# Two-layer graph network with edge attention and a weighted graph convolution

A Trainium2 kernel in raw Bass, and a series of changes to it. Each change is traced through the code, then its result is given.

The kernel counts edges per node block with one-hot matmuls and scatters their rows, grouped by source, to the DRAM table `rows_s`. `project` builds the node tables in sets of seven blocks of 128 nodes: ScalarE copies a set, TensorE transposes it and multiplies each block into its own PSUM bank, and ScalarE and VectorE split the result into three bf16 parts in `c.lut` while the sync queue stores another part to DRAM. The edge passes work on groups of four tiles, look up source values by one-hot matmuls against `c.lut`, and fetch target values by indirect DMA. Buffers rotate over two or four slots, and counting semaphores order the engines inside each `nc.Block()`.

## The inputs

The reference program's inputs, by name, type and shape:

~~~text
x: float32 [6250, 128]
src: int32 [206250]
dst: int32 [206250]
edge_attr_70: float32 [206250, 70]
L0_gnn_Wf: float32 [449, 128]
L0_gnn_bf: float32 [128]
L0_gnn_Wq: float32 [128, 128]
L0_gnn_Wk: float32 [128, 128]
L0_gnn_Wa: float32 [128, 1]
L0_gnn_Wu: float32 [128, 128]
L0_gnn_bu: float32 [128]
L1_gnn_mlp_w1: float32 [256, 64]
L1_gnn_mlp_b1: float32 [64]
L1_gnn_mlp_w2: float32 [64, 1]
L1_gnn_mlp_b2: float32 [1]
L1_gnn_conv_w: float32 [128, 128]
L1_gnn_conv_b: float32 [128]
~~~

## The kernel

This version passes the check below. Parts that the changes do not touch are left out, as marked.

~~~python
import numpy as np
from contextlib import ExitStack
import concourse.bass as bass
from concourse import mybir
f32 = mybir.dt.float32
bf16 = mybir.dt.bfloat16
i32 = mybir.dt.int32
ALU = mybir.AluOpType
ACT = mybir.ActivationFunctionType
AX = mybir.AxisListType
P = 128
G = 4
U = 2
UB = 4
FIRST = 4
SET = 7
UNIT = (2, 4)
FAR = 1 << 20
EPS = 1e-5
SRC_1, DST_LO, DST_HI, DST, DROW = 65, 66, 67, 68, 69
META = 5
class Plan:
# ... lines 23 to 37 left out
def gnn(nc, x, src, dst, edge_attr, Wf, bf, Wq, Wk, Wa, Wu, bu, w1, b1, w2, b2, conv_w, conv_b, out):
# ... lines 39 to 52 left out
    c.rows_s = nc.dram_tensor("rows_by_source", [pl.rows[0] + nb * UNIT[0] * P, attr], f32).ap()
    c.rows_d = nc.dram_tensor("messages_by_target", [pl.rows[1] + nb * UNIT[1] * P, ZW], f32).ap()
    c.tab_b = nc.dram_tensor("table_b", [nb * P, d], f32).ap()
    c.tab_q = nc.dram_tensor("table_q", [nb * P, hid], f32).ap()
    c.blk_dram = nc.dram_tensor("block_of_unit", [2, pl.map], i32).ap()
    ctx = ExitStack()
    with ctx:
        def sb(name, shape, dt=f32):
            return ctx.enter_context(nc.sbuf_tensor(name, shape, dt))
# ... lines 62 to 99 left out
        c.weights_in = ctx.enter_context(nc.semaphore("weights_in"))
        with nc.sbuf_tensor("fill_s", [P, G, attr], f32) as c.fill_s, nc.sbuf_tensor("fill_d", [P, G, ZW], f32) as c.fill_d:
# ... lines 102 to 105 left out
        with nc.sbuf_tensor("lut0", [P, nb * 3 * AGW], bf16) as c.lut:
# ... lines 107 to 119 left out
class Scope:
    def __init__(self, nc, tag):
        self.nc, self.tag, self.ctx = nc, tag, ExitStack()
# ... lines 123 to 126 left out
    def sb(self, name, shape, dt=f32):
        return self.ctx.enter_context(self.nc.sbuf_tensor(f"{self.tag}_{name}", shape, dt))
    def bank(self, name, banks=1, dt=f32):
        return self.ctx.enter_context(self.nc.psum_tensor(f"{self.tag}_{name}", [P, banks * 2048 // mybir.dt.size(dt)], dt))
    def sem(self, name):
        return self.ctx.enter_context(self.nc.semaphore(f"{self.tag}_{name}"))
    def sems(self, names):
        return [self.sem(n) for n in names.split()]
def setup_phase(nc, c):
    pl, nb, d, hid, ef, attr = c.pl, c.nb, c.d, c.hid, c.ef, c.attr
    with Scope(nc, "setup") as s:
# ... lines 138 to 140 left out
        with nc.Block() as block:
            @block.gpsimd
            def _(pool):
                nc.gpsimd.iota(c.iota_i[:, :], pattern=[[1, P]], base=0, channel_multiplier=0).then_inc(s_iota, 1)
                nc.gpsimd.iota(c.part_i[:, :], pattern=[[0, 1]], base=0, channel_multiplier=1).then_inc(s_iota, 1)
                nc.gpsimd.iota(c.unit_i[:, :], pattern=[[1, pl.map // P]], base=0,
                               channel_multiplier=pl.map // P).then_inc(s_iota, 1)
            @block.vector
            def _(dve):
# ... lines 150 to 155 left out
                v.memset(fill_d[:, :, d:d + 1], -1.0).then_inc(s_fill, 1)
                v.memset(c.ones[:, :], 1.0).then_inc(s_const, 1)
                v.memset(c.ones_b[:, :], 1.0).then_inc(s_const, 1)
                v.memset(c.zeros[:, :], 0.0).then_inc(s_const, 1)
# ... lines 160 to 190 left out
def sort_phase(nc, c):
    pl, nb, attr = c.pl, c.nb, c.attr
    C = pl.cols
    whole = pl.full * P
    with Scope(nc, "sort") as s:
# ... lines 196 to 210 left out
        NT = pl.map // P
# ... lines 212 to 217 left out
        SLOTS = 4
# ... lines 219 to 232 left out
        with nc.Block() as block:
            @block.sync
            def _(sp):
                sp.wait_ge(s_pad, 1)
                for k, key in enumerate((c.src, c.dst)):
                    sp.dma_start(ends[:, k, 0:pl.full], key[0:whole].rearrange("(p r) -> p r", p=P)).then_inc(s_ends, 16)
                    sp.dma_start(ends[0:pl.rest, k, pl.full:pl.full + 1],
                                 key[whole:].rearrange("(p r) -> p r", r=1)).then_inc(s_ends, 16)
                sp.wait_ge(s_bot, 1)
                for k in range(2):
                    sp.dma_start(c.blk_dram[k, :].rearrange("(p r) -> p r", p=P), bot_i[:, k, :]).then_inc(s_blkw, 16)
                sp.wait_ge(s_blkw, 32)
                sp.dma_start(c.blk[0:1, :, :], c.blk_dram.rearrange("(a k) r -> a k r", a=1)).then_inc(s_blkr, 16)
                sp.wait_ge(s_blkr, 16)
            @block.vector
            def _(dve):
                v = nc.vector
                v.memset(ends[:, :, :], nb * P).then_inc(s_pad, 1)
                v.memset(edge[:, :, :, :], 0.0).then_inc(s_pad, 1)
                v.memset(c.accd[:, c.LAST, :], 0.0).then_inc(s_pad, 1)
                dve.wait_ge(s_ends, 64)
                n = 0
# ... lines 255 to 318 left out
            def _(act):
                n = 0
                for k in range(2):
                    view = (c.rows_s, c.rows_d)[k][0:pl.rows[k], :].rearrange("(g p r) n -> g p (r n)", p=P, r=G)
                    for g in range(-(-pl.e // (UNIT[k] * P)) * UNIT[k] // G, pl.groups[k]):
                        act.dma_start(view[g, :, :], fills[k][:, :, :].rearrange("p r n -> p (r n)")).then_inc(s_tails, 16)
                        n += 1
                act.wait_ge(s_tails, 16 * n)
            @block.tensor
            def _(pe):
                pe.wait_ge(s_cnt, 2 * nb + 2)
                nc.tensor.matmul(pre[0][:, :, 0:nb], c.ones[:, :], count[:, :, :], start=True, stop=True).then_inc(s_tot, 1)
        (row_cast, rank_a, rank_b, run_ready, hot_ready, prefix_ready, row_bits_b, row_bits_c, row_bits_e, row_ready,
         fields_ready, filled_s, x_in, pool_step) = s.sems(
# ... lines 333 to 338 left out
        LAST = groups - 1
        assert pl.peeled == G - 1
        with nc.Block() as block:
            attr_v = c.edge_attr[0:whole, :].rearrange("(p r) n -> p (r n)", p=P)
            @block.sync
            def _(sp):
                fill_padding(sp, c, 0, 0, half_blocks, "sp_last_run", filled_s)
                def body(at):
                    q = at.slot(SLOTS)
                    wait(sp, edge_done[q], at.uses(SLOTS, 0, -1) * (16 * G))
                    if at.last:
                        sp.dma_start(edge[:, q, 0:pl.peeled, :].rearrange("p g n -> p (g n)"),
                                     attr_v[:, LAST * G * attr:]).then_inc(edge_in[q], 16)
                        sp.dma_start(edge[0:pl.rest, q, pl.peeled, :], c.edge_attr[whole:, :]).then_inc(edge_in[q], 16)
                    else:
                        sp.dma_start(edge[:, q, :, :].rearrange("p g n -> p (g n)"),
                                     attr_v[:, bass.ds(at.g() * (G * attr), G * attr)]).then_inc(edge_in[q], 16)
                run_groups(sp, groups, 0, body, peel=1)
            @block.vector
            def _(dve):
# ... lines 359 to 368 left out
                def rows(at):
# ... lines 370 to 372 left out
                    v.tensor_tensor(rank[:, u, :, :, :], pre[u][:, :, :].rearrange("p k (g b) -> p k g b", b=nb),
                                    run[:, :, :].unsqueeze(2).to_broadcast([P, 2, G, nb]), ALU.add).then_inc(rank_a, 1)
                    dve.wait_ge(rank_a, at.g(1))
                    v.tensor_tensor(run[:, :, :], run[:, :, :], add[u][:, :, :], ALU.add).then_inc(run_ready, 1)
# ... lines 377 to 411 left out
            def _(pe):
                t = nc.tensor
                def body(at):
                    u = at.slot(U)
                    pe.wait_ge(hot_ready, at.g(1))
                    wait(pe, run_ready, at.g(1 - U))
                    t.matmul(pre[u][:, :, :], c.earlier_b[:, :], hot[:, u, :, :], start=True, stop=False)
                    for k in range(1, G):
                        t.matmul(pre[u][:, :, k * nb:], c.ones_b[:, :], hot[:, u, :, 0:(G - k) * nb],
                                 start=False, stop=(k == G - 1))
                    for k in range(G):
                        last = t.matmul(add[u][:, :, :], c.ones_b[:, :], hot[:, u, :, k * nb:(k + 1) * nb],
                                        start=(k == 0), stop=(k == G - 1))
                    last.then_inc(prefix_ready, 1)
                run_groups(pe, groups, 0, body)
            @block.scalar
            def _(act):
                fill_padding(act, c, 0, half_blocks, nb, "act_last_run", filled_s)
                x_loads = load_x(c, act, c.accd, x_in)
                def body(at):
                    q = at.slot(SLOTS)
                    act.wait_ge(edge_in[q], at.uses(SLOTS) * 16 + (16 if at.last else 0))
                    nc.scalar.activation(edge[:, q, :, SRC_1:DST],
                                         lo[:, :, at.tiles()].rearrange("p f g -> p g f"), ACT.Copy)
                    nc.scalar.activation(edge_i[:, q, :, DST], ends[:, 1, at.tiles()], ACT.Copy)
                    act.wait_ge(row_ready, at.g(1))
                    nc.scalar.activation(edge_i[:, q, :, DROW], row_i[:, q, 1, :], ACT.Copy).then_inc(fields_ready, 1)
                run_groups(act, groups, 0, body, peel=1)
                act.wait_ge(c.weights_in, 16 * c.weight_loads)
                act.wait_ge(x_in, x_loads)
            @block.gpsimd
            def _(pool):
                limit = pool.to_reg(pl.rows[0] - 1)
                pool.wait_ge(filled_s, nb * 16)
                def body(at):
                    q = at.slot(SLOTS)
                    pool.wait_ge(fields_ready, at.g(1))
                    pool.sem_inc(pool_step, 1)
                    for j in range(G):
                        nc.gpsimd.indirect_dma_start(
                            c.rows_s[0:pl.rows[0], :], bass.IndirectOffsetOnAxis(row_i[:, q, 0, j:j + 1], 0), edge[:, q, j, :], None,
                            bounds_check=limit, oob_is_err=False).then_inc(edge_done[q], 16)
                run_groups(pool, groups, 0, body)
                for q in range(SLOTS):
                    pool.wait_ge(edge_done[q], -(-(groups - q) // SLOTS) * 16 * G)
# ... lines 457 to 491 left out
def wait(eng, sem, value):
    if not isinstance(value, int) or value > 0:
        eng.wait_ge(sem, value)
def load_x(c, eng, dest, sem):
    whole = c.LAST * P
    step = 12
    x_v = c.x[0:whole, :].rearrange("(b p) n -> p b n", p=P)
    for b in range(0, c.LAST, step):
        eng.dma_start(dest[:, b:b + step, :], x_v[:, b:b + step, :]).then_inc(sem, 16)
    eng.dma_start(dest[0:c.pl.tail, c.LAST, :], c.x[whole:, :]).then_inc(sem, 16)
    return 16 * (-(-c.LAST // step) + 1)
def normalise(nc, c, tag, x):
    nb, d = c.nb, c.d
    with Scope(nc, f"norm{tag}") as s:
# ... lines 506 to 508 left out
        with nc.Block() as block:
            @block.vector
            def _(dve):
                v = nc.vector
                n = 0
                def link(ins):
                    nonlocal n
                    n += 1
                    ins.then_inc(s_step, 1)
                    dve.wait_ge(s_step, n)
                mean, var, rstd = c.stat[:, 0, :], c.stat[:, 1, :], c.stat[:, 2, :]
                link(v.tensor_reduce(mean, x, AX.X, ALU.add))
                link(v.tensor_scalar(mean, mean, 1.0 / d, None, ALU.mult))
                link(v.tensor_tensor(c.hn[:, :, :], x, wide(mean), ALU.subtract))
                link(v.tensor_tensor(c.accd, c.hn[:, :, :], c.hn[:, :, :], ALU.mult))
                v.tensor_reduce(var, c.accd, AX.X, ALU.add).then_inc(s_var, 1)
                dve.wait_ge(s_std, 1)
                link(v.reciprocal(rstd, var))
                v.scalar_tensor_tensor(c.hn[:, :, :], c.hn[:, :, :], 0.0, wide(rstd), ALU.max,
                                       ALU.mult).then_inc(s_step, 1)
                dve.wait_ge(s_step, n + 1)
            @block.scalar
            def _(act):
                var = c.stat[:, 1, :]
                act.wait_ge(s_var, 1)
                nc.scalar.activation(var, var, ACT.Sqrt, bias=c.eps_t[:, 0:1], scale=1.0 / d).then_inc(s_std, 1)
def project(nc, c, tag, products, take_act, take_dve, end_dve=None, store=None):
    nb, d = c.nb, c.d
    assert nb % SET == 0
    last = nb // SET - 1
    HALVES = ((0, 4), (4, SET))
    with Scope(nc, f"project{tag}") as s:
        copy = s.sb("copy", [P, SET, d])
        turned_sb = s.sb("turned_sb", [P, SET * P])
        ps_t = s.bank("ps_t")
        ps_n = [s.bank(f"ps_n{p}") for p in range(SET)]
        s.rest = s.sb("rest", [P, SET, 256])
        s.keep = s.sb("keep", [P, SET, d])
        (copied, turned, turned_copied, projected, s.kept, s.taken, s.step, out0, out1) = s.sems(
            "copied turned turned_copied projected kept taken step out0 out1")
        s.out = (out0, out1)
        with nc.Block() as block:
            def run(eng, before, body):
                if before is not None:
                    before(0, 0)
                with eng.Fori(0, last) as i:
                    body(i, False)
                body(last, True)
            @block.scalar
            def _(act):
                act.sem_inc(out0, 16)
                act.sem_inc(out1, 16)
                def copy_step(i, k):
                    if not (isinstance(i, int) and i + k == 0):
                        act.wait_ge(turned, (i + k) * 2)
                    nc.scalar.activation(copy[:, :, :], c.hn[:, bass.ds(i * SET + k * SET, SET), :], ACT.Copy).then_inc(copied, 1)
                def evacuate(i, k):
                    if not (isinstance(i, int) and i + k == 0):
                        act.wait_ge(projected, (i + k) * SET)
                    for h, (a, b) in enumerate(HALVES):
                        act.wait_ge(turned, (i + k) * 2 + (h + 1))
                        nc.scalar.activation(turned_sb[:, a * P:b * P], ps_t[:, 0:(b - a) * P], ACT.Copy).then_inc(turned_copied, 1)
                def before(i, k):
                    copy_step(i, k)
                    evacuate(i, k)
                def body(i, is_last):
                    for p in range(SET):
                        if take_act is not None:
                            act.wait_ge(projected, i * SET + (p + 1))
                            take_act(s, act, i, p, ps_n[p])
                        if p == 1 and not is_last:
                            copy_step(i, 1)
                    if not is_last:
                        evacuate(i, 1)
                run(act, before, body)
            @block.tensor
            def _(pe):
                pe.sem_inc(s.taken, SET)
                pe.sem_inc(s.kept, SET)
                def turn_step(i, k):
                    pe.wait_ge(copied, i + (k + 1))
                    for h, (a, b) in enumerate(HALVES):
                        if not (isinstance(i, int) and i + k == 0 and h == 0):
                            pe.wait_ge(turned_copied, (i + k) * 2 + h)
                        for p in range(a, b):
                            ins = nc.tensor.transpose(ps_t[:, (p - a) * P:(p - a + 1) * P], copy[:, p, :], c.ident[:, :])
                        ins.then_inc(turned, 1)
                def body(i, is_last):
                    for p in range(SET):
                        pe.wait_ge(turned_copied, i * 2 + (1 if p < HALVES[0][1] else 2))
                        pe.wait_ge(s.taken, i * SET + (p + 1))
                        if take_act is not None:
                            pe.wait_ge(s.kept, i * SET + (p + 1))
                        def matmul(a, b, weights, start=True, stop=True, lhsT=turned_sb[:, p * P:(p + 1) * P]):
                            return nc.tensor.matmul(ps_n[p][:, a:b], lhsT, weights, start=start, stop=stop)
                        products(matmul).then_inc(projected, 1)
                    if not is_last:
                        turn_step(i, 1)
                run(pe, turn_step, body)
            @block.vector
            def _(dve):
                def body(i, is_last):
                    for p in range(SET):
                        if take_act is not None:
                            dve.wait_ge(s.kept, i * SET + (p + 1 + SET))
                        else:
                            dve.wait_ge(projected, i * SET + (p + 1))
                        take_dve(s, dve, i, p, ps_n[p])
                    if end_dve is not None:
                        end_dve(s, dve, i)
                run(dve, None, body)
            @block.sync
            def _(sp):
                if store is not None:
                    def body(i, is_last):
                        for h, (a, b) in enumerate(HALVES):
                            sp.wait_ge(s.kept, i * SET + (b + SET))
                            store(s, sp, i, a, b).then_inc(s.out[h], 16)
                    run(sp, None, body)
                    for sem in s.out:
                        sp.wait_ge(sem, 16 * (last + 2))
def store_free(s, act, i, p):
    if p in (0, 4):
        act.wait_ge(s.out[p // 4], i * 16 + 16)
def split_step(s, dve, i, table, width):
    v = s.nc.vector
    blocks = bass.ds(i * SET, SET)
    rest = s.rest[:, :, 0:width]
    dve.wait_ge(s.taken, i * SET + 2 * SET)
    v.tensor_copy(table[:, blocks, 1, :], rest).then_inc(s.step, 1)
    dve.wait_ge(s.step, i * 2 + 1)
    v.tensor_tensor(table[:, blocks, 2, :], rest, table[:, blocks, 1, :], ALU.subtract).then_inc(s.step, 1)
    dve.wait_ge(s.step, i * 2 + 2)
def layer0_nodes(nc, c):
    nb, d = c.nb, c.d
    normalise(nc, c, "0", c.accd)
    with Scope(nc, "fold") as s:
        ps_w = s.bank("ps_w")
        s_w, s_turn, s_m = s.sems("s_w s_turn s_m")
        with nc.Block() as block:
            @block.tensor
            def _(pe):
                nc.tensor.transpose(ps_w[:, 0:P], c.wq[:, :], c.ident[:, :])
                nc.tensor.transpose(ps_w[:, P:2 * P], c.wk[:, :], c.ident[:, :]).then_inc(s_turn, 1)
                pe.wait_ge(s_w, 4)
                nc.tensor.matmul(ps_w[:, 2 * P:3 * P], c.wqkT[:, 0, :], c.wqkT[:, 1, :], start=True,
                                 stop=True).then_inc(s_m, 1)
            @block.vector
            def _(dve):
                v = nc.vector
                v.tensor_scalar(c.bias_f[:, :], c.bias_f[:, :], 1.0, None, ALU.add)
                v.tensor_tensor(c.wnode[:, 0:d], c.wf[:, 0, :], c.wf[:, 2, :], ALU.add).then_inc(s_w, 1)
                v.tensor_tensor(c.wnode[:, 2 * d:3 * d], c.wf[:, 1, :], c.wf[:, 2, :], ALU.subtract).then_inc(s_w, 1)
                dve.wait_ge(s_turn, 1)
                v.tensor_scalar(c.wqkT[:, 0, :], ps_w[:, 0:P], c.wa[:, 0:1], float(d) ** -0.5, ALU.mult,
                                ALU.mult).then_inc(s_w, 1)
                v.tensor_copy(c.wqkT[:, 1, :], ps_w[:, P:2 * P]).then_inc(s_w, 1)
                dve.wait_ge(s_m, 1)
                v.tensor_copy(c.wnode[:, d:2 * d], ps_w[:, 2 * P:3 * P]).then_inc(s_w, 1)
                dve.wait_ge(s_w, 5)
    table = c.lut[:, :].rearrange("p (b k n) -> p b k n", k=3, n=c.AGW)
    def products(matmul):
        matmul(0, 3 * d, c.wnode[:, :], stop=False)
        return matmul(0, d, c.bias_f[0:1, :], start=False, lhsT=c.ones[0:1, :])
    def take_act(s, act, i, p, ps):
        store_free(s, act, i, p)
        nc.scalar.activation(s.keep[:, p, :], ps[:, 2 * d:3 * d], ACT.Copy)
        nc.scalar.activation(table[:, bass.ds(i * SET + p, 1), 0, :], ps[:, 0:2 * d].unsqueeze(1), ACT.Copy).then_inc(s.kept, 1)
    def take_dve(s, dve, i, p, ps):
        nc.vector.tensor_tensor(s.rest[:, p:p + 1, :], ps[:, 0:2 * d].unsqueeze(1), table[:, bass.ds(i * SET + p, 1), 0, :],
                                ALU.subtract).then_inc(s.taken, 1)
    def end_dve(s, dve, i):
        split_step(s, dve, i, table, 2 * d)
    def store(s, sp, i, a, b):
        return sp.dma_start(c.tab_b.rearrange("(b p) n -> p b n", p=P)[:, bass.ds(i * SET + a, b - a), :], s.keep[:, a:b, :])
    project(nc, c, "0", products, take_act, take_dve, end_dve, store)
def load_blocks(eng, c, key, at, ahead, regs):
    n = len(regs)
    eng.load(regs, c.blk[0:1, key, bass.ds(at.g(ahead) * n, n)])
    return [eng.snap(r, min_val=0, max_val=c.nb - 1) for r in regs]
def source_hots(c, out, at, ahead):
    for j in range(G):
        last = c.nc.vector.tensor_scalar(out[:, j, :], c.iota1_b[:, :], c.meta[:, at.tile(j, ahead), 0],
                                         None, ALU.is_equal)
    return last
def turn(c, ps, hot):
    for j in range(G):
        last = c.nc.tensor.transpose(ps[:, j * P:(j + 1) * P], hot[:, j, :], c.ident_b[:, :])
    return last
def group_rows(rows, at):
    view = rows.rearrange("(g p r) n -> g p (r n)", p=P, r=G)
    return view[bass.ds(at.g(), 1), :, :].rearrange("a p n -> (a p) n")
def layer0_edges(nc, c):
    pl, nb, d, ef, attr = c.pl, c.nb, c.d, c.ef, c.attr
    ZW, AGW = c.ZW, c.AGW
    groups = pl.groups[0]
    PER = G // UNIT[0]
    with Scope(nc, "layer0") as s:
# ... lines 707 to 732 left out
        with nc.Block() as block:
            @block.sync
            def _(sp):
                def body(at):
                    q = at.slot(4)
                    wait(sp, attr_turned, at.g(1 - 4))
                    wait(sp, fields_ready, at.g(1 - 4))
                    wait(sp, pre_ready, at.g(1 - 4))
                    sp.dma_start(row[:, q, :, :].rearrange("p g n -> p (g n)"), group_rows(c.rows_s[0:pl.rows[0], :], at)).then_inc(row_in[q], 16)
                run_groups(sp, groups, 0, body)
            @block.gpsimd
            def _(pool):
                limit = pool.to_reg(pl.n - 1)
                def body(at):
                    q = at.slot(4)
                    pool.wait_ge(row_in[q], at.uses(4) * 16)
                    wait(pool, pre_ready, at.g(1 - 4))
                    pool.sem_inc(gather_step, 1)
                    for j in range(G):
                        nc.gpsimd.indirect_dma_start(
                            bt[:, q, j, :], None, c.tab_b[0:pl.n, :],
                            bass.IndirectOffsetOnAxis(row_i[:, q, j, DST:DST + 1], 0),
                            bounds_check=limit, oob_is_err=False).then_inc(b_in[q], 16)
                run_groups(pool, groups, 0, body)
            @block.scalar
            def _(act):
# ... lines 759 to 765 left out
                def evacuate_hot(at, ahead):
                    act.wait_ge(turned, at.g(ahead + 1))
                    wait(act, g_ready, at.g(ahead + 1 - 2))
                    a.activation(hot_t[:, at.slot(2, ahead), :], ps_hot[:, :], ACT.Copy).then_inc(hot_t_ready, 1)
# ... lines 770 to 798 left out
            def _(dve):
# ... lines 800 to 841 left out
                def body(at):
                    if at.has(0):
                        blocks = load_blocks(dve, c, 0, at, 0, regs)
                    def between(step):
                        if step == 0 and at.has(5):
                            sources(at, 5)
# ... lines 848 to 865 left out
            def _(pe):
# ... lines 867 to 875 left out
                def turn_hot(at, ahead):
# ... lines 877 to 879 left out
                    for j in range(G):
                        last = t_.transpose(ps_hot[:, j * P:(j + 1) * P], hot[:, q, j, :], c.ident[:, :])
                    last.then_inc(turned, 1)
                def look_up(at, ahead):
                    t = at.slot(2, ahead)
# ... lines 885 to 888 left out
                    def matmul(out, j, k, start, stop, part):
                        return t_.matmul(out, hot_t[:, t, j * P:(j + 1) * P],
                                         c.lut[:, bass.ds(blocks[j // UNIT[0]] * (3 * AGW) + (k * AGW + part * d), d)],
                                         start=start, stop=stop)
                    for j in range(G):
                        for k in range(3):
                            matmul(ps_a[t][:, j, :], j, k, k == 0, False, 0)
                        last = t_.matmul(ps_a[t][:, j, :], attr_t[:, t, j * P:(j + 1) * P], c.w4[:, :],
                                         start=False, stop=True)
                    last.then_inc(a_ready, 1)
                    wait(pe, prod_ready, at.g(ahead + 1 - 2))
# ... lines 900 to 903 left out
                def sum_up(at, ahead):
                    t, q = at.slot(2, ahead), at.slot(4, ahead)
                    pe.wait_ge(z_ready, at.g(ahead + 1))
                    wait(pe, added, at.g(ahead + 1 - 2) * PER + 1 if at.groups is None or at.u + ahead >= 2 else 0)
                    for j in range(G):
                        b, k = j // UNIT[0], j % UNIT[0]
                        last = t_.matmul(ps_sum[t][:, b * ZW:(b + 1) * ZW], hot[:, q, j, :], z[:, t, j, :],
                                         start=(k == 0), stop=(k == UNIT[0] - 1))
                    last.then_inc(sums_ready, 1)
                def body(at):
                    if at.has(5):
                        turn_attr(at, 5)
                    if at.has(1):
                        sum_up(at, 1)
                    if at.has(4):
                        look_up(at, 4)
                    if at.has(5):
                        turn_hot(at, 5)
                run_groups(pe, groups, 5, body)
def layer0_update(nc, c):
    nb, d, hid = c.nb, c.d, c.hid
    with Scope(nc, "update") as s:
        s_step, s_exp, s_x = s.sems("s_step s_exp s_x")
        with nc.Block() as block:
            @block.scalar
            def _(act):
                nc.scalar.activation(c.stat[:, 3, :], c.acc3[:, :, d], ACT.Exp, scale=-1.0).then_inc(s_exp, 1)
            @block.sync
            def _(sp):
                sp.wait_ge(s_step, 1)
                sp.wait_ge(s_x, load_x(c, sp, c.xn, s_x))
            @block.vector
            def _(dve):
                v = nc.vector
                v.memset(c.xn[:, c.LAST, :], 0.0).then_inc(s_step, 1)
                dve.wait_ge(s_exp, 1)
                v.tensor_tensor(c.acc3[:, :, 0:d], c.acc3[:, :, 0:d],
                                c.stat[:, 3, :].unsqueeze(2).to_broadcast([P, nb, d]), ALU.mult).then_inc(s_step, 1)
                dve.wait_ge(s_step, 2)
                v.tensor_tensor(c.hn[:, :, :], c.hn[:, :, :], c.acc3[:, :, 0:d], ALU.add).then_inc(s_step, 1)
                dve.wait_ge(s_step, 3)
    def product(matmul):
        matmul(0, d, c.wu[:, :], stop=False)
        return matmul(0, d, c.bias_u[0:1, :], start=False, lhsT=c.ones[0:1, :])
    def add_x(s, dve, i, p, ps):
        b = bass.ds(i * SET + p, 1)
        nc.vector.tensor_tensor(c.xn[:, b, :], c.xn[:, b, :], ps[:, 0:d].unsqueeze(1), ALU.add).then_inc(s.taken, 1)
    project(nc, c, "u", product, None, add_x)
    normalise(nc, c, "1", c.xn[:, :, :])
    table = c.lut[:, 0:c.X_AT].rearrange("p (b k n) -> p b k n", k=3, n=hid)
    def products(matmul):
        matmul(0, 2 * hid + d, c.wnode1[:, :], stop=False)
        return matmul(0, hid, c.bias_1[0:1, :], start=False, lhsT=c.ones[0:1, :])
    def take_act(s, act, i, p, ps):
        store_free(s, act, i, p)
        nc.scalar.activation(s.keep[:, p, 0:hid], ps[:, hid:2 * hid], ACT.Copy)
        nc.scalar.activation(table[:, bass.ds(i * SET + p, 1), 0, :], ps[:, 0:hid].unsqueeze(1), ACT.Copy).then_inc(s.kept, 1)
    def take_dve(s, dve, i, p, ps):
        nc.vector.tensor_tensor(s.rest[:, p:p + 1, 0:hid], ps[:, 0:hid].unsqueeze(1), table[:, bass.ds(i * SET + p, 1), 0, :],
                                ALU.subtract)
        nc.vector.tensor_copy(c.hn[:, bass.ds(i * SET + p, 1), :], ps[:, 2 * hid:2 * hid + d].unsqueeze(1)).then_inc(s.taken, 1)
    def end_dve(s, dve, i):
        split_step(s, dve, i, table, hid)
    def store(s, sp, i, a, b):
        return sp.dma_start(c.tab_q.rearrange("(b p) n -> p b n", p=P)[:, bass.ds(i * SET + a, b - a), :],
                            s.keep[:, a:b, 0:hid])
    project(nc, c, "1", products, take_act, take_dve, end_dve, store)
def weights_pass(nc, c):
    pl, nb, d, hid = c.pl, c.nb, c.d, c.hid
    groups = pl.groups[0]
    PER = G // UNIT[0]
    with Scope(nc, "weights") as s:
        want = s.sb("want", [P, 4, G], i32)
        hot = s.sb("hot", [P, 2, G, P], bf16)
        hot_t = s.sb("hot_t", [P, 2, G * P], bf16)
        qt = s.sb("qt", [P, 4, G, hid])
        pre = s.sb("pre", [P, 2, G, hid])
        act_h = s.sb("act_h", [P, 2, G, hid])
        c.fill_d = s.sb("fill_d", [P, G, c.ZW])
        half_tanh = s.sb("half_tanh", [P, 2, G])
        weight = s.sb("weight", [P, 2, G])
        b2_half = s.sb("b2_half", [P, 1])
        hot_lo = s.sb("hot_lo", [P, 2, G, P])
# ... lines 987 to 990 left out
        q_in = [s.sem(f"q_in{q}") for q in range(4)]
        (filled_d, fill_ready, half_ready, hot_ready, turned, hot_t_ready, want_ready, p_ready, pre_ready, gelu_ready, prod_ready,
         logit_ready, tanh_ready, weight_ready, hi_ready, summed, sigmoid_ready, gather_step) = s.sems(
            "filled_d fill_ready half_ready hot_ready turned hot_t_ready want_ready p_ready pre_ready gelu_ready prod_ready "
            "logit_ready tanh_ready weight_ready hi_ready summed sigmoid_ready gather_step")
        with nc.Block() as block:
            @block.sync
            def _(sp):
                sp.wait_ge(fill_ready, 2)
                fill_padding(sp, c, 1, 0, nb, "sp_last_run_d", filled_d)
                sp.wait_ge(filled_d, nb * 16)
            @block.gpsimd
            def _(pool):
                limit = pool.to_reg(pl.n - 1)
                def body(at):
                    q = at.slot(4)
                    pool.wait_ge(want_ready, at.g(1))
                    wait(pool, pre_ready, at.g(1 - 4))
                    pool.sem_inc(gather_step, 1)
                    for j in range(G):
                        nc.gpsimd.indirect_dma_start(
                            qt[:, q, j, :], None, c.tab_q[0:pl.n, :],
                            bass.IndirectOffsetOnAxis(want[:, q, j:j + 1], 0),
                            bounds_check=limit, oob_is_err=False).then_inc(q_in[q], 16)
                run_groups(pool, groups, 0, body)
            @block.scalar
            def _(act):
                a = nc.scalar
                def body(at):
# ... lines 1020 to 1028 left out
                    if at.has(4):
                        act.wait_ge(turned, at.g(5))
                        wait(act, p_ready, at.g(5 - 2))
                        a.activation(hot_t[:, at.slot(2, 4), :], ps_hot[:, 0:G * P], ACT.Copy).then_inc(hot_t_ready, 1)
# ... lines 1033 to 1041 left out
            def _(dve):
# ... lines 1043 to 1057 left out
                def hots(at, ahead):
                    wait(dve, turned, at.g(ahead + 1 - 2))
                    source_hots(c, hot[:, at.slot(2, ahead), :, :], at, ahead).then_inc(hot_ready, 1)
                def target_hots(at):
# ... lines 1062 to 1067 left out
                    for j in range(G):
                        v.tensor_scalar(hot_lo[:, t, j, :], c.iota[:, :], c.meta[:, at.tile(j), 1], None, ALU.is_equal)
                    dve.wait_ge(hi_ready, at.g(0) * 2 + 1)
                    dve.wait_ge(weight_ready, at.g(1))
                    v.tensor_tensor(hot_hi[:, t, :, :], hot_hi[:, t, :, :],
                                    weight[:, t, :].unsqueeze(2).to_broadcast([P, G, nb]), ALU.mult).then_inc(hi_ready, 1)
                def body(at):
                    if at.has(2):
# ... lines 1076 to 1091 left out
            def _(pe):
                t_ = nc.tensor
                regs = [pe.alloc_register(f"pe_w_blk{j}") for j in range(PER)]
                def turn_group(at, ahead):
                    pe.wait_ge(hot_ready, at.g(ahead + 1))
                    wait(pe, hot_t_ready, at.g(ahead))
                    turn(c, ps_hot, hot[:, at.slot(2, ahead), :, :]).then_inc(turned, 1)
                def look_up(at, ahead):
                    t = at.slot(2, ahead)
# ... lines 1101 to 1123 left out
                run_groups(pe, groups, 4, body)
                t_.matmul(ps_deg[:, 0:nb], c.zeros[:, :], c.zeros[:, 0:nb], start=False, stop=True).then_inc(summed, 1)
def scale_nodes(nc, c):
    nb, d = c.nb, c.d
    with Scope(nc, "scale") as s:
        s_step, s_root = s.sems("s_step s_root")
        with nc.Block() as block:
            @block.vector
            def _(dve):
                v = nc.vector
                n = 0
                def link(ins):
                    nonlocal n
                    n += 1
                    ins.then_inc(s_step, 1)
                    dve.wait_ge(s_step, n)
                dve.wait_ge(s_root, 1)
                link(v.reciprocal(c.dinv[:, :], c.stat[:, 1, :]))
                link(v.tensor_tensor(c.hn[:, :, :], c.hn[:, :, :], c.dinv[:, :].unsqueeze(2).to_broadcast([P, nb, d]), ALU.mult))
                x_lut = c.lut[:, c.X_AT:c.X_AT + nb * 3 * d].rearrange("p (b k n) -> p b k n", k=3, n=d)
                link(v.tensor_copy(x_lut[:, :, 0, :], c.hn[:, :, :]))
                link(v.tensor_tensor(c.accd, c.hn[:, :, :], x_lut[:, :, 0, :], ALU.subtract))
                link(v.tensor_copy(x_lut[:, :, 1, :], c.accd))
                link(v.tensor_tensor(x_lut[:, :, 2, :], c.accd, x_lut[:, :, 1, :], ALU.subtract))
            @block.scalar
            def _(act):
                nc.scalar.activation(c.stat[:, 1, :], c.stat[:, 0, :], ACT.Sqrt).then_inc(s_root, 1)
                act.wait_ge(s_root, 1)
def message_pass(nc, c):
    pl, nb, d = c.pl, c.nb, c.d
    ZW = c.ZW
    groups = pl.groups[0]
    PER = G // UNIT[0]
    with Scope(nc, "message") as s:
# ... lines 1158 to 1166 left out
        with nc.Block() as block:
            @block.gpsimd
            def _(pool):
                limit = pool.to_reg(pl.rows[1] - 1)
                def body(at):
                    q = at.slot(4)
                    pool.wait_ge(want_ready, at.g(1))
                    pool.wait_ge(msg_ready, at.g(1))
                    pool.sem_inc(scatter_step, 1)
                    for j in range(G):
                        nc.gpsimd.indirect_dma_start(
                            c.rows_d[0:pl.rows[1], :], bass.IndirectOffsetOnAxis(want[:, q, j:j + 1], 0), msg[:, q, j, :], None,
                            bounds_check=limit, oob_is_err=False).then_inc(sent[q], 16)
                run_groups(pool, groups, 0, body)
                for q in range(4):
                    pool.wait_ge(sent[q], -(-(groups - q) // 4) * 16 * G)
            @block.scalar
            def _(act):
                a = nc.scalar
                def body(at):
                    if at.has(2):
                        act.wait_ge(turned, at.g(3))
                        wait(act, x_ready, at.g(3 - 2))
                        a.activation(hot_t[:, at.slot(2, 2), :], ps_hot[:, 0:G * P], ACT.Copy).then_inc(hot_t_ready, 1)
                    if at.has(0):
                        q = at.slot(4)
                        wait(act, sent[q], at.uses(4, 0, -1) * (16 * G))
                        a.activation(msg[:, q, :, d], c.meta[:, at.tiles(), 1], ACT.Copy)
                        a.activation(want[:, q, :], c.where[:, 1, at.tiles()], ACT.Copy).then_inc(want_ready, 1)
                run_groups(act, groups, 2, body)
            @block.vector
            def _(dve):
                v = nc.vector
                def body(at):
                    if at.has(3):
                        wait(dve, turned, at.g(4 - 2))
                        source_hots(c, hot[:, at.slot(2, 3), :, :], at, 3).then_inc(hot_ready, 1)
                    if at.has(0):
                        q = at.slot(4)
                        dve.wait_ge(x_ready, at.g(1))
                        wait(dve, sent[q], at.uses(4, 0, -1) * (16 * G))
                        v.tensor_tensor(msg[:, q, :, 0:d], ps_x[at.slot(2)],
                                        c.ew[:, at.tiles()].unsqueeze(2).to_broadcast([P, G, d]), ALU.mult).then_inc(msg_ready, 1)
                run_groups(dve, groups, 3, body)
            @block.tensor
            def _(pe):
                t_ = nc.tensor
                regs = [pe.alloc_register(f"pe_m_blk{j}") for j in range(PER)]
                def body(at):
# ... lines 1216 to 1226 left out
                    if at.has(2):
                        pe.wait_ge(hot_ready, at.g(3))
                        wait(pe, hot_t_ready, at.g(2))
                        turn(c, ps_hot, hot[:, at.slot(2, 2), :, :]).then_inc(turned, 1)
                run_groups(pe, groups, 2, body)
def target_pass(nc, c):
# ... lines 1233 to 1243 left out
            def _(sp):
                def body(at):
                    q = at.slot(4)
                    wait(sp, sums_ready, at.g(1 - 4))
                    sp.dma_start(msg[:, q, :, :].rearrange("p g n -> p (g n)"), group_rows(c.rows_d[0:pl.rows[1], :], at)).then_inc(msg_in[q], 16)
                run_groups(sp, groups, 0, body)
# ... lines 1250 to 1271 left out
            def _(pe):
                t_ = nc.tensor
                def body(at):
                    q = at.slot(4)
                    pe.wait_ge(hot_ready, at.g(1))
                    if at.has(-4):
                        pe.wait_ge(added, at.g(2 - 4))
                    for j in range(G):
                        last = t_.matmul(ps[q][:, 0:d], hot[:, q, j, :], msg[:, q, j, 0:d], start=(j == 0), stop=(j == G - 1))
                    last.then_inc(sums_ready, 1)
                run_groups(pe, groups, 0, body)
def finish(nc, c):
    nb, d, pl = c.nb, c.d, c.pl
    with Scope(nc, "finish") as s:
        s_step, s_out = s.sems("s_step s_out")
        with nc.Block() as block:
            @block.vector
            def _(dve):
                v = nc.vector
                v.tensor_tensor(c.xn[:, :, :], c.xn[:, :, :],
                                c.bias_c[:, :].unsqueeze(1).to_broadcast([P, nb, d]), ALU.add)
                v.tensor_tensor(c.accd, c.accd, c.hn[:, :, :], ALU.add).then_inc(s_step, 1)
                dve.wait_ge(s_step, 1)
                v.tensor_tensor(c.accd, c.accd, c.dinv[:, :].unsqueeze(2).to_broadcast([P, nb, d]), ALU.mult).then_inc(s_step, 1)
                dve.wait_ge(s_step, 2)
                v.tensor_tensor(c.accd, c.accd, c.xn[:, :, :], ALU.add).then_inc(s_step, 1)
            @block.sync
            def _(sp):
                whole = c.LAST * P
                sp.wait_ge(s_step, 3)
                sp.dma_start(c.out[0:whole, :].rearrange("(b p) n -> p b n", p=P), c.accd[:, 0:c.LAST, :]).then_inc(s_out, 16)
                sp.dma_start(c.out[whole:, :], c.accd[0:pl.tail, c.LAST, :]).then_inc(s_out, 16)
                sp.wait_ge(s_out, 32)
_INS = ["x", "src", "dst", "edge_attr_70", "L0_gnn_Wf", "L0_gnn_bf", "L0_gnn_Wq", "L0_gnn_Wk", "L0_gnn_Wa",
        "L0_gnn_Wu", "L0_gnn_bu", "L1_gnn_mlp_w1", "L1_gnn_mlp_b1", "L1_gnn_mlp_w2", "L1_gnn_mlp_b2",
        "L1_gnn_conv_w", "L1_gnn_conv_b"]
def kernel(**inputs):
# ... lines 1309 to 1312 left out
    for name in _INS:
        a = np.ascontiguousarray(inputs[name])
        arrays[name] = a
        args.append(nc.dram_tensor(name, a.shape, mybir.dt.from_np(a.dtype), kind="ExternalInput").ap())
    out = nc.dram_tensor("out", inputs["x"].shape, f32, kind="ExternalOutput").ap()
# ... lines 1318 to 1321 left out
~~~

## The check

Each version is built for the chip and then run in the instruction-level simulator with its race detector on. The run must end, and the outputs must be finite and agree with the reference within bounds. A version can fail by a data race (a PSUM bank conflict among them), a semaphore race, a deadlock, NaN or inf, wrong values, a read of memory that it has not written, or a refusal by the build. The simulator fills memory that was never written with NaN and refuses most reads of bytes that still belong to an earlier tile.

## Change 1, to the kernel above

This one passes the check and is taken as given; some later changes start from it.

~~~diff
--- before.py
+++ after.py
@@ -544,8 +544,8 @@
         ps_n = [s.bank(f"ps_n{p}") for p in range(SET)]
         s.rest = s.sb("rest", [P, SET, 256])
         s.keep = s.sb("keep", [P, SET, d])
-        (copied, turned, turned_copied, projected, s.kept, s.taken, s.step, out0, out1) = s.sems(
-            "copied turned turned_copied projected kept taken step out0 out1")
+        (copied, turned, turned_copied, projected, s.kept, s.taken, s.biased, s.step, out0, out1) = s.sems(
+            "copied turned turned_copied projected kept taken biased step out0 out1")
         s.out = (out0, out1)
         with nc.Block() as block:
             def run(eng, before, body):
@@ -599,8 +599,8 @@
                         pe.wait_ge(s.taken, i * SET + (p + 1))
                         if take_act is not None:
                             pe.wait_ge(s.kept, i * SET + (p + 1))
-                        def matmul(a, b, weights, start=True, stop=True, lhsT=turned_sb[:, p * P:(p + 1) * P]):
-                            return nc.tensor.matmul(ps_n[p][:, a:b], lhsT, weights, start=start, stop=stop)
+                        def matmul(a, b, weights, p=p):
+                            return nc.tensor.matmul(ps_n[p][:, a:b], turned_sb[:, p * P:(p + 1) * P], weights, start=True, stop=True)
                         products(matmul).then_inc(projected, 1)
                     if not is_last:
                         turn_step(i, 1)
@@ -622,7 +622,7 @@
                 if store is not None:
                     def body(i, is_last):
                         for h, (a, b) in enumerate(HALVES):
-                            sp.wait_ge(s.kept, i * SET + (b + SET))
+                            sp.wait_ge(s.biased, i * SET + b)
                             store(s, sp, i, a, b).then_inc(s.out[h], 16)
                     run(sp, None, body)
                     for sem in s.out:
@@ -668,8 +668,7 @@
                 dve.wait_ge(s_w, 5)
     table = c.lut[:, :].rearrange("p (b k n) -> p b k n", k=3, n=c.AGW)
     def products(matmul):
-        matmul(0, 3 * d, c.wnode[:, :], stop=False)
-        return matmul(0, d, c.bias_f[0:1, :], start=False, lhsT=c.ones[0:1, :])
+        return matmul(0, 3 * d, c.wnode[:, :])
     def take_act(s, act, i, p, ps):
         store_free(s, act, i, p)
         nc.scalar.activation(s.keep[:, p, :], ps[:, 2 * d:3 * d], ACT.Copy)
@@ -677,6 +676,7 @@
     def take_dve(s, dve, i, p, ps):
         nc.vector.tensor_tensor(s.rest[:, p:p + 1, :], ps[:, 0:2 * d].unsqueeze(1), table[:, bass.ds(i * SET + p, 1), 0, :],
                                 ALU.subtract).then_inc(s.taken, 1)
+        nc.vector.tensor_tensor(s.keep[:, p, :], s.keep[:, p, :], c.bias_f[:, :], ALU.add).then_inc(s.biased, 1)
     def end_dve(s, dve, i):
         split_step(s, dve, i, table, 2 * d)
     def store(s, sp, i, a, b):
@@ -922,6 +922,7 @@
                 run_groups(pe, groups, 5, body)
 def layer0_update(nc, c):
     nb, d, hid = c.nb, c.d, c.hid
+    x_loads = 16 * (-(-c.LAST // 12) + 1)
     with Scope(nc, "update") as s:
         s_step, s_exp, s_x = s.sems("s_step s_exp s_x")
         with nc.Block() as block:
@@ -941,10 +942,12 @@
                                 c.stat[:, 3, :].unsqueeze(2).to_broadcast([P, nb, d]), ALU.mult).then_inc(s_step, 1)
                 dve.wait_ge(s_step, 2)
                 v.tensor_tensor(c.hn[:, :, :], c.hn[:, :, :], c.acc3[:, :, 0:d], ALU.add).then_inc(s_step, 1)
-                dve.wait_ge(s_step, 3)
+                dve.wait_ge(s_x, x_loads)
+                v.tensor_tensor(c.xn[:, :, :], c.xn[:, :, :],
+                                c.bias_u[:, :].unsqueeze(1).to_broadcast([P, nb, d]), ALU.add).then_inc(s_step, 1)
+                dve.wait_ge(s_step, 4)
     def product(matmul):
-        matmul(0, d, c.wu[:, :], stop=False)
-        return matmul(0, d, c.bias_u[0:1, :], start=False, lhsT=c.ones[0:1, :])
+        return matmul(0, d, c.wu[:, :])
     def add_x(s, dve, i, p, ps):
         b = bass.ds(i * SET + p, 1)
         nc.vector.tensor_tensor(c.xn[:, b, :], c.xn[:, b, :], ps[:, 0:d].unsqueeze(1), ALU.add).then_inc(s.taken, 1)
@@ -952,8 +955,7 @@
     normalise(nc, c, "1", c.xn[:, :, :])
     table = c.lut[:, 0:c.X_AT].rearrange("p (b k n) -> p b k n", k=3, n=hid)
     def products(matmul):
-        matmul(0, 2 * hid + d, c.wnode1[:, :], stop=False)
-        return matmul(0, hid, c.bias_1[0:1, :], start=False, lhsT=c.ones[0:1, :])
+        return matmul(0, 2 * hid + d, c.wnode1[:, :])
     def take_act(s, act, i, p, ps):
         store_free(s, act, i, p)
         nc.scalar.activation(s.keep[:, p, 0:hid], ps[:, hid:2 * hid], ACT.Copy)
@@ -962,6 +964,7 @@
         nc.vector.tensor_tensor(s.rest[:, p:p + 1, 0:hid], ps[:, 0:hid].unsqueeze(1), table[:, bass.ds(i * SET + p, 1), 0, :],
                                 ALU.subtract)
         nc.vector.tensor_copy(c.hn[:, bass.ds(i * SET + p, 1), :], ps[:, 2 * hid:2 * hid + d].unsqueeze(1)).then_inc(s.taken, 1)
+        nc.vector.tensor_tensor(s.keep[:, p, 0:hid], s.keep[:, p, 0:hid], c.bias_1[:, :], ALU.add).then_inc(s.biased, 1)
     def end_dve(s, dve, i):
         split_step(s, dve, i, table, hid)
     def store(s, sp, i, a, b):
~~~

## Change 2, to the kernel above

~~~diff
--- before.py
+++ after.py
@@ -952,8 +952,7 @@
     normalise(nc, c, "1", c.xn[:, :, :])
     table = c.lut[:, 0:c.X_AT].rearrange("p (b k n) -> p b k n", k=3, n=hid)
     def products(matmul):
-        matmul(0, 2 * hid + d, c.wnode1[:, :], stop=False)
-        return matmul(0, hid, c.bias_1[0:1, :], start=False, lhsT=c.ones[0:1, :])
+        return matmul(0, 2 * hid + d, c.wnode1[:, :])
     def take_act(s, act, i, p, ps):
         store_free(s, act, i, p)
         nc.scalar.activation(s.keep[:, p, 0:hid], ps[:, hid:2 * hid], ACT.Copy)
~~~

The change removes the matmul that adds `c.bias_1` to columns 0 to `hid` of the second layer's node projection and leaves one matmul per block. Two things are to be checked: whether `bias_1` still enters the pre-activation formed from `table` and `tab_q` exactly once, and whether the remaining matmul opens and closes its accumulation group in `ps_n[p]` before `projected` is raised.

In the kernel above, the second matmul of `products` multiplied `c.ones[0:1, :]` by `c.bias_1[0:1, :]`. That added the bias row to columns 0 to `hid` of all 128 rows of `ps_n[p]`. Those columns have two readers: `take_act` copies `ps[:, 0:hid]` into slice 0 of `table`, and `take_dve` puts the difference into `s.rest`, from which `split_step` fills slices 1 and 2. The diff alters neither these readers nor `weights_pass`. The three slices now add up to the bare product with `c.wnode1`, and `tab_q` comes from columns `hid` to `2 * hid`, which the removed matmul never touched. Each edge's pre-activation loses one `bias_1`.

The remaining call takes the defaults `start=True, stop=True`, so one instruction opens and closes the group, and its completion raises `projected` by 1 per block, which is the count that ScalarE awaits before `take_act`; VectorE waits on `kept`, which `take_act` raises behind that wait. This place holds.

The shifted pre-activation goes into the MLP that makes the edge weights, which scale `hot_hi` through `weight` and the messages through `c.ew`. The values written to `out` are therefore wrong.

Verdict: it gives wrong values.

Result: the version gave wrong values.

~~~text
output 0 (6250, 128): relative error 2.285e-02 (under 2e-2 is asked for); farthest at (1302, 35): -25.971805572509766 for -7.2427592277526855
~~~

## Change 3, on top of change 1

~~~diff
--- before.py
+++ after.py
@@ -599,8 +599,8 @@
                         pe.wait_ge(s.taken, i * SET + (p + 1))
                         if take_act is not None:
                             pe.wait_ge(s.kept, i * SET + (p + 1))
-                        def matmul(a, b, weights, p=p):
-                            return nc.tensor.matmul(ps_n[p][:, a:b], turned_sb[:, p * P:(p + 1) * P], weights, start=True, stop=True)
+                        def matmul(a, b, weights, start=True, stop=True, lhsT=turned_sb[:, p * P:(p + 1) * P]):
+                            return nc.tensor.matmul(ps_n[p][:, a:b], lhsT, weights, start=start, stop=stop)
                         products(matmul).then_inc(projected, 1)
                     if not is_last:
                         turn_step(i, 1)
@@ -932,7 +932,7 @@
             @block.sync
             def _(sp):
                 sp.wait_ge(s_step, 1)
-                sp.wait_ge(s_x, load_x(c, sp, c.xn, s_x))
+                assert load_x(c, sp, c.xn, s_x) == x_loads
             @block.vector
             def _(dve):
                 v = nc.vector
~~~

The change gives `project`'s `matmul` helper back its `start`, `stop` and `lhsT` parameters, and replaces the sync queue's wait on `s_x` with an assertion on `load_x`'s return value. Two things are to be checked: whether VectorE's wait for `x_loads` on `s_x` orders every access to `c.xn` after all its loads, and whether the helper's defaults select the same `turned_sb` slice and flags.

`load_x` issues one DMA for every 12 blocks below `c.LAST` and one for the tail, each adding 16 to `s_x`, and returns `16 * (-(-c.LAST // step) + 1)` with `step = 12`. `x_loads` is the same expression, so the assertion holds while the kernel is built, and the call inside it still issues the loads. They follow `sp.wait_ge(s_step, 1)`, which the memset of block `c.LAST` raises. VectorE runs `dve.wait_ge(s_x, x_loads)` before it adds `c.bias_u`, and that count needs every load complete. The later users, `add_x`, `normalise` with tag "1" and `finish`, touch `c.xn` on VectorE behind this wait. The first place holds.

The helper is defined anew for each `p`, and its default `lhsT=turned_sb[:, p * P:(p + 1) * P]` is evaluated at that moment. `ps_n[p]` is looked up at the call, but `products(matmul)` stands in the same iteration, so `p` is unchanged. All three product functions pass only columns and weights, so they get `start=True, stop=True`: one matmul that opens and closes its group, on the right slice and bank.

Verdict: it passes the check.

Result: the version passed the check.

## Change 4, on top of change 1

~~~diff
--- before.py
+++ after.py
@@ -932,7 +932,7 @@
             @block.sync
             def _(sp):
                 sp.wait_ge(s_step, 1)
-                sp.wait_ge(s_x, load_x(c, sp, c.xn, s_x))
+                assert load_x(c, sp, c.xn, s_x) == x_loads
             @block.vector
             def _(dve):
                 v = nc.vector
~~~

The change replaces the sync queue's wait on `s_x` in `layer0_update` with an assertion that `load_x` returns `x_loads`. Two things are to be checked: whether VectorE's own wait on `s_x` orders every later access to `c.xn` after all the loads, and whether every increment of `s_x` has landed before the "update" scope releases that semaphore.

Three kinds of writer meet in `c.xn`: the memset of block `c.LAST`, the loads, and VectorE's later adds. The sync queue issues the loads after `sp.wait_ge(s_step, 1)`, so the memset is complete. VectorE itself runs `dve.wait_ge(s_x, x_loads)` before it adds `c.bias_u`, and then waits for `s_step` at 4: memset, multiply, add and bias add. The later users, `add_x`, `normalise` with tag "1" and `finish`, access `c.xn` on VectorE behind both waits. The dropped wait stood on the sync queue, which does not read `c.xn`.

`load_x` issues one DMA per 12 blocks below `c.LAST` plus one for the tail, each adding 16, and returns `16 * (-(-c.LAST // step) + 1)` with `step = 12`. `x_loads` is that same expression, so the assertion holds and the wait names the full sum of increments. The Trainium skill's page "DMA: Bandwidth & Descriptors" states that only the full count means that all data has landed. VectorE cannot finish the block below that sum, so no increment is outstanding when the scope releases `s_x`.

Verdict: it passes the check.

Result: the version passed the check.
